# A change to a kernel

A Trainium2 kernel in raw Bass. Each change is traced through the code before it is run; then its result is given, and at the end why.

## The inputs

From the reference program:

~~~python
kernel_name = 'mk_adj_seq_d4_adj_r2_c84df9'
~~~

The reference program's inputs, by name, type and shape:

~~~text
x: float32 [8, 1024, 256]
adj: float32 [8, 1024, 1024]
L0_gnn_fc_w: float32 [256, 256]
L0_gnn_fc_b: float32 [256]
L0_gnn_q_w: float32 [1, 256]
L0_gnn_q_b: float32 [1]
L0_gnn_k_w: float32 [1, 256]
L0_gnn_k_b: float32 [1]
L1_gnn_Wq: float32 [256, 256]
L1_gnn_bq: float32 [256]
L1_gnn_Wk: float32 [256, 256]
L1_gnn_bk: float32 [256]
L1_gnn_Wc: float32 [256, 256]
L1_gnn_gamma: float32 [256]
L1_gnn_beta: float32 [256]
L2_gnn_Wq: float32 [256, 256]
L2_gnn_bq: float32 [256]
L2_gnn_Wk: float32 [256, 256]
L2_gnn_bk: float32 [256]
L2_gnn_Wv: float32 [256, 256]
L2_gnn_bv: float32 [256]
L2_gnn_Wo: float32 [256, 256]
L2_gnn_bo: float32 [256]
L2_gnn_gamma: float32 [256]
L2_gnn_beta: float32 [256]
L3_gnn_Wq: float32 [256, 256]
L3_gnn_bq: float32 [256]
L3_gnn_Wk: float32 [256, 256]
L3_gnn_bk: float32 [256]
L3_gnn_Wv: float32 [256, 256]
L3_gnn_bv: float32 [256]
L3_gnn_Wo: float32 [256, 256]
L3_gnn_bo: float32 [256]
L3_gnn_g1: float32 [256]
L3_gnn_b1: float32 [256]
L3_gnn_g2: float32 [256]
L3_gnn_b2: float32 [256]
L3_gnn_Wf1: float32 [256, 1024]
L3_gnn_bf1: float32 [1024]
L3_gnn_Wf2: float32 [1024, 256]
L3_gnn_bf2: float32 [256]
~~~

## The kernel

This version passes the check below. Parts that the changes do not touch are left out, as marked.

~~~python
from contextlib import ExitStack
import concourse.bass as bass
from concourse import mybir
F32 = mybir.dt.float32
BF16 = mybir.dt.bfloat16
ACT = mybir.ActivationFunctionType
ALU = mybir.AluOpType
AX = mybir.AxisListType
P = 128
N = 1024
D = 256
T = N // P
C = D // P
HALF = 512
H = 8
DK = D // H
FF = 4 * D
F = FF // P
AUG = 3 * DK + 1
LAG = 3
RING = 4
POOL_TILES = (0, 2, 3, 5, 7)
DVE_TILES = tuple(t for t in range(T) if t not in POOL_TILES)
EARLY_EXPS = (1, 2, 5, 6)
EARLY_MASKS = (3, 4, 6, 7)
EPS = 1e-5
AUG_DMAS = 6
AUG_COUNT = 16 * 2 * AUG_DMAS
LOWEST = -3.0e38
LINEAR = [
    ("y1_t", range(4), "AD"), ("q1", range(4), "AD"), ("v1", range(4), "AD"),
    ("y2_t", range(2), "AD"), ("q2.0", range(1), "D"), ("k2.0", range(1), "D"),
# ... lines 33 to 40 left out
PART_UNITS = [(0, 0, 0), (0, 1, 0), (0, 0, 1), (0, 1, 1), (1, 0, 0), (1, 0, 1), (1, 1, 0), (1, 1, 1)]
UPPER = ("proj0", "q2.1", "k2.1", "v2", "q3.1", "k3.1", "v3")
UNITS = [(name, i, owners[i % len(owners)]) for name, units, owners in LINEAR for i in units]
PLACE = {(name, i): at for at, (name, i, _) in enumerate(UNITS)}
N_LIN = len(UNITS)
N_ACT = sum(o == "A" for _, _, o in UNITS)
N_DVE = N_LIN - N_ACT
LIN_BANKS = 4
def bank_of(name, i):
    return PLACE[(name, i)] % LIN_BANKS + (LIN_BANKS if name in UPPER else 0)
CONSTS = 8
NORM_ORDER = [(0, 0, 0), (0, 1, 0), (0, 2, 0), (0, 0, 1), (0, 1, 1), (0, 3, 0), (0, 2, 1), (0, 3, 1),
              *((1, i, 1) for i in range(4))]
SCALED_AFTER = {(1, 0): 0, (2, 0): 1, (0, 1): 2, (2, 1): 3}
NORMS = T + len(NORM_ORDER)
DVE_STEPS = 127
DVE_STEPS_START = 10
def emptied_before(name, i):
    at = PLACE[(name, i)]
    a = sum(o == "A" for _, _, o in UNITS[:at])
    return a, at - a
def build(nc, a, out):
    B = out.shape[0]
    with ExitStack() as ctx:
        def sb(name, shape, dt=F32):
            return ctx.enter_context(nc.sbuf_tensor(name, shape, dt))
        def sem(name):
            return ctx.enter_context(nc.semaphore(name))
        ps = ctx.enter_context(nc.psum_tensor("ps", [P, 8, HALF], F32))
        flat = ps[:, :, :].rearrange("p b n -> p (b n)")
        x_in = sb("x_in", [P, T, D])
        y = sb("y", [P, T, D])
        y_t = sb("y_t", [P, C, N])
        o_t = y_t
        values = sb("values", [P, T, D])
        x_hat = values
        mask = sb("mask", [P, T, N])
        sums_t = sb("sums_t", [P, C, N])
        region_q = sb("region_q", [P, 4096])
        region_k = sb("region_k", [P, 4096])
        region_p = sb("region_p", [P, 4096])
        q_aug = region_q[:, :].bitcast(BF16).rearrange("p (h n) -> p h n", h=H)
        k_aug = region_k[:, :].bitcast(BF16).rearrange("p (h n) -> p h n", h=H)
        probs = region_p[:, :].rearrange("p (r n) -> p r n", r=RING)
        parts = [region_p[:, 0:2 * N].bitcast(BF16).rearrange("p (s n) -> p s n", s=4),
                 sums_t[:, :, :].rearrange("p c n -> p (c n)").bitcast(BF16).rearrange("p (s n) -> p s n", s=4)]
# ... lines 87 to 89 left out
        q_t = region_q[:, 0:C * N].rearrange("p (c n) -> p c n", c=C)
        scores = region_p[:, 0:3 * N].rearrange("p (r n) -> p r n", r=3)
        x_t = region_q[:, 0:C * N].rearrange("p (c n) -> p c n", c=C)
        slack = sums_t
        probs_t = region_k[:, 0:2 * N].rearrange("p (r t q) -> p r t q", r=2, t=T)
        hidden = [region_q[:, :].rearrange("p (f n) -> p f n", f=4),
                  region_k[:, :].rearrange("p (f n) -> p f n", f=4)]
        fcw = region_q[:, 0:C * D].rearrange("p (c n) -> p c n", c=C)
        bias_rep = region_q[:, 1024:1024 + 3 * C * P].rearrange("p (s c n) -> p s c n", s=3, c=C)
        v_head = [sb(f"v_head{i}", [P, T, 2 * DK]) for i in range(2)]
        o_raw = [sb(f"o_raw{i}", [P, HALF]) for i in range(2)]
        row_max = [sb(f"row_max{i}", [P, T]) for i in range(2)]
        row_max_bf = [sb(f"row_max_bf{i}", [P, T], BF16) for i in range(2)]
        max_rows = [sb(f"max_rows{i}", [T, P], BF16) for i in range(2)]
        w = {n: sb(f"w_{n}", [P, C, D + (n == "fc")]) for n in
             ("fc", "q1", "k1", "c1", "q2", "k2", "v2", "o2", "q3", "k3", "v3", "o3")}
        wf1 = sb("wf1", [P, C, FF])
        wf2 = sb("wf2", [P, F, D])
        rows = {n: sb(f"r_{n}", [P, D]) for n in
# ... lines 109 to 124 left out
        ones = sb("ones", [P, P])
# ... lines 126 to 149 left out
        const_made = sem("const_made")
# ... lines 151 to 160 left out
        act_emptied = sem("act_emptied")
# ... lines 162 to 183 left out
        max_done = sem("max_done")
        max_cast = sem("max_cast")
        rows_done = sem("rows_done")
        rows_taken = sem("rows_taken")
        max_row_in = [sem(f"max_row_in{i}") for i in range(2)]
        st_done = sem("st_done")
        exp_done = sem("exp_done")
        masked_dve = sem("masked_dve")
        masked_pool = sem("masked_pool")
        v_ready = sem("v_ready")
        pv_done = sem("pv_done")
        o_out = sem("o_out")
        o_moved = [sem(f"o_moved{i}") for i in range(2)]
        inverted = sem("inverted")
        o_normal = sem("o_normal")
        residual = sem("residual")
        passed = sem("passed")
        stats_ready = sem("stats_ready")
        var_ready = sem("var_ready")
# ... lines 203 to 206 left out
        shifted = sem("shifted")
        normal = sem("normal")
        ff2_done = sem("ff2_done")
        ff2_emptied = sem("ff2_emptied")
        stored = sem("stored")
        per_graph = [(x_loaded, 16), (ones_loaded, 16), (lin_done, PLACE[("x_t", 0)]),
                     (act_emptied, emptied_before("x_t", 0)[0]), (x_biased, 1), (dve_emptied, N_DVE),
                     (dve_step, DVE_STEPS - DVE_STEPS_START), (hi_ready, 8 * C), (nat_done, 2 * H * T),
                     (max_done, 2 * H * T), (st_done, 2 * H * 2 * T), (exp_done, 2 * H * 2 * T),
                     (masked_dve, 2 * H * len(DVE_TILES)), (masked_pool, 2 * H * len(POOL_TILES)),
                     (pv_done, 2 * H * T), (o_normal, 6), (inverted, 4), (residual, 3), (ff2_done, 4), (ff2_emptied, 4), (stored, 64)]
        per_graph += [(s, 32) for s in mask_loaded] + [(s, AUG_COUNT) for s in aug_loaded]
        per_graph += [(s, 16 * H) for s in max_row_in] + [(s, 64 * H) for s in o_moved]
        per_graph += [(s, T) for s in (pen_ready, mask_used, s_done, slack_done, leaky_done, t_dve, y_ready, g_ready,
                                       e_ready, g3_ready)]
        per_graph += [(s, 2 * T) for s in (s_ready, p_ready, t_done, t_act, av_done, av_taken, normal)]
        per_graph += [(s, 2 * H) for s in (max_cast, rows_done, rows_taken, v_ready, o_out)]
        per_graph += [(normal_y, 4), (scaled, 4), (shifted, 4), (power_done, len(NORM_ORDER))]
        per_graph += [(s, NORMS) for s in (stats_ready, var_ready, rstd_ready)]
        def norm_count(b, layer, i, k):
            return b * NORMS + T + NORM_ORDER.index((layer, i, k)) + 1
        def att(b, layer, h, per, c):
            pair, k = h
            return (b * (2 * H) + pair * 2) * per + (layer * H + k) * per + c
        FIRST = (0, 0)
        def ahead(head, n=1):
            pair, k = head
            return pair, k + n
        def rows_moved(b, layer, h, i):
            return att(b, layer, h, 32, -32 * i)
        def max_rows_in(b, layer, h, i):
            return att(b, layer, h, 8, -8 * i)
        def number(head):
            pair, k = head
            return pair * 2 + k
        def times(b, per):
            return b[0] * per + b[1] * per if isinstance(b, tuple) else b * per
        def wait_lin(eng, b, name, i):
            eng.wait_ge(lin_done, times(b, N_LIN) + PLACE[(name, i)] + 1)
        def wait_emptied(eng, b, name, i):
            na, nd = emptied_before(name, i)
            if UNITS[PLACE[(name, i)]][2] == "A":
                eng.wait_ge(act_emptied, times(b, N_ACT) + na + 1)
            else:
                eng.wait_ge(dve_emptied, times(b, N_DVE) + nd + 1)
        def wait_all_emptied(eng, b, name, n):
            na, nd = emptied_before(name, n - 1)
            last_a = UNITS[PLACE[(name, n - 1)]][2] == "A"
            eng.wait_ge(act_emptied, times(b, N_ACT) + na + last_a)
            eng.wait_ge(dve_emptied, times(b, N_DVE) + nd + (not last_a))
        setup_dmas, weight_dmas = [], []
        block = ctx.enter_context(nc.Block())
        @block.sync
        def _(sp):
            def load(dst, src, first=False):
                sp.dma_start(dst, src).then_inc(setup_in if first else weights_in, 16)
                (setup_dmas if first else weight_dmas).append(1)
            def tiled(name):
                return a[name].rearrange("(c p) n -> p c n", p=P)
            def load_row(key, name, first=False):
                load(rows[key][:, :], a[name].rearrange("(a n) -> a n", a=1).broadcast_to([P, D]), first)
            def load_x(at):
                sp.dma_start(x_in[:, :, :], a["x"][at].rearrange("(t p) d -> p t d", p=P)).then_inc(x_loaded, 16)
            def load_adjacency(at, t):
                sp.dma_start(mask[:, t, :], a["adj"][at, t * P:(t + 1) * P, :]).then_inc(mask_loaded[t], 16)
            load(fcw, tiled("L0_gnn_fc_w"), True)
            for key, name in (("q_w", "L0_gnn_q_w"), ("k_w", "L0_gnn_k_w"), ("fc_b", "L0_gnn_fc_b"),
# ... lines 274 to 298 left out
            load(bf1[:, :], a["L3_gnn_bf1_columns"])
            sp.wait_ge(const_made, CONSTS)
            def graph(b, last):
                for t in range(T):
# ... lines 303 to 307 left out
                for layer in range(2):
                    def max_row(h):
                        if h >= 2:
                            sp.wait_ge(max_row_in[h % 2], max_rows_in(b, layer, (0, h), h % 2))
                            sp.sem_inc(passed, 1)
                        sp.wait_ge(rows_taken, att(b, layer, (0, h), 1, 1))
                        sp.dma_start(q_aug[AUG - 1:AUG, h, :], max_rows[h % 2][:, :]).then_inc(max_row_in[h % 2], 16)
                    for g in range(C):
                        wait_emptied(sp, b, "k" + "23"[layer] + "." + str(g), 1)
                        q_high, q_low, k_high, k_low = (parts[g][:, s, :] for s in range(4))
                        for j in range(4):
                            for aug, stack in ((q_aug, (q_high, q_low, q_high)), (k_aug, (k_high, k_high, k_low))):
                                for r, part in enumerate(stack):
                                    sp.dma_start(aug[r * DK:(r + 1) * DK, 4 * g + j, :],
                                                 part[j * DK:(j + 1) * DK, :]).then_inc(aug_loaded[4 * g + j], 16)
                            if (g, j) == (1, 0):
                                max_row(0)
# ... lines 325 to 350 left out
        def _(pe):
# ... lines 352 to 371 left out
            def turn(name, i, group):
                bank = free_bank(name, i)
                for j in range(4):
                    t = 4 * (i // 2) + j
                    last = nc.tensor.transpose(ps[:, bank, j * P:(j + 1) * P],
                                               group[:, t, (i % 2) * P:(i % 2 + 1) * P], ident[:, :])
                last.then_inc(lin_done, 1)
            def free_bank(name, i):
                bank = bank_of(name, i)
                for before, j, _ in reversed(UNITS[:PLACE[(name, i)]]):
                    if bank_of(before, j) == bank:
                        wait_emptied(pe, graph[0], before, j)
                        return bank
                pe.wait_ge(act_emptied, times(graph[0], N_ACT))
                pe.wait_ge(dve_emptied, times(graph[0], N_DVE))
                return bank
            def nodes_by(name, i, lhs, rhs, tiles):
                bank = 4 + i if name == "ff2" else free_bank(name, i)
                for j in range(2):
                    t = 2 * i + j
                    for c in range(tiles):
                        last = nc.tensor.matmul(ps[:, bank, j * D:(j + 1) * D], lhs(c, t), rhs[:, c, :],
                                                start=(c == 0), stop=(c == tiles - 1))
                last.then_inc(ff2_done if name == "ff2" else lin_done, 1)
            def features_by(name, i, weight, half, m):
                bank = free_bank(name, i)
                for c in range(C):
                    last = nc.tensor.matmul(ps[:, bank, :], weight[:, c, m * P:(m + 1) * P],
                                            y_t[:, c, half * HALF:(half + 1) * HALF],
                                            start=(c == 0), stop=(c == C - 1))
                last.then_inc(lin_done, 1)
            def output_products(b, layer, name):
                def product(i, j, c):
                    return nc.tensor.matmul(ps[:, bank_of(name, i), j * D:(j + 1) * D], y_tile(c, 2 * i + j),
                                            w[name][:, c, :], start=(c == 0), stop=(c == C - 1))
# ... lines 407 to 416 left out
            def y_tile(c, t):
                return y_t[:, c, t * P:(t + 1) * P]
            def attend(b, layer, t):
# ... lines 420 to 429 left out
                if t > 0:
# ... lines 431 to 438 left out
                    last.then_inc(av_done, 1)
            def head(b, layer, h, i, scores_two_ahead, first=False):
                for t in range(T):
                    rows_now = t == 2 and (scores_two_ahead or i == 0)
                    if rows_now:
                        pe.wait_ge(exp_done, att(b, layer, h, 2 * T, 2 * t))
                        rows_of_maxima(b, layer, ahead(h), 1 - i)
                    if scores_two_ahead:
                        scores_for_maximum(b, layer, ahead(h, 2), t)
                    if t == 0:
                        pe.wait_ge(max_row_in[i], max_rows_in(b, layer, ahead(h, 2), i))
                    for c in range(2):
                        if c == 1 and rows_now:
                            pe.wait_ge(rows_taken, att(b, layer, ahead(h), 1, 1))
                        if c == 1 and first and t == 0:
                            pe.wait_ge(rows_taken, att(b, layer, h, 1, 1))
                        pe.wait_ge(exp_done, att(b, layer, h, 2 * T, 2 * t + c - 1))
                        for m in range(2):
                            last = nc.tensor.matmul(ps[64 * m:64 * m + 64, 4 + c, :],
                                                    k_aug[0:AUG, number(h), t * P + 64 * m:t * P + 64 * m + 64],
                                                    q_aug[0:AUG, number(h), c * HALF:(c + 1) * HALF],
                                                    start=True, stop=True)
                        last.then_inc(st_done, 1)
                    if t >= LAG:
                        with_values(b, layer, h, i, t - LAG)
                    elif not first:
                        with_values(b, layer, ahead(h, -1), 1 - i, T - LAG + t)
            def scores_for_maximum(b, layer, h, t, wait=True):
                if wait:
                    pe.wait_ge(max_done, att(b, layer, h, T, t - 1))
                for c in range(2):
                    for m in range(2):
                        last = nc.tensor.matmul(ps[64 * m:64 * m + 64, 2 * (t % 2) + c, :],
                                                q_aug[0:AUG - 1, number(h), t * P + 64 * m:t * P + 64 * m + 64],
                                                k_aug[0:AUG - 1, number(h), c * HALF:(c + 1) * HALF],
                                                start=True, stop=True)
                last.then_inc(nat_done, 1)
            def rows_of_maxima(b, layer, h, i):
                pe.wait_ge(max_cast, att(b, layer, h, 1, 1))
                nc.tensor.transpose(ps[0:T, 5, 0:P // 2].bitcast(BF16), row_max_bf[i][:, :],
                                    ident_bf[:, :]).then_inc(rows_done, 1)
            def with_values(b, layer, h, i, t):
                if t in DVE_TILES:
                    pe.wait_ge(masked_dve, att(b, layer, h, len(DVE_TILES), DVE_TILES.index(t) + 1))
                else:
                    pe.wait_ge(masked_pool, att(b, layer, h, len(POOL_TILES), POOL_TILES.index(t) + 1))
                if t == 0:
                    pe.wait_ge(v_ready, att(b, layer, h, 1, 1))
                    pe.wait_ge(o_out, att(b, layer, h, 1, -1))
                for c in range(2):
                    last = nc.tensor.matmul(ps[64 * c:64 * c + 64, 6 + i, :], v_head[i][:, t, :],
                                            probs[:, t % RING, c * HALF:(c + 1) * HALF],
                                            start=(t == 0), stop=(t == T - 1))
                last.then_inc(pv_done, 1)
            def head_loaded(b, layer, h):
                pe.wait_ge(aug_loaded[h], b * AUG_COUNT + 16 * AUG_DMAS * (layer + 1))
            def heads(b, layer, v):
                head_loaded(b, layer, 0)
                for t in range(T):
                    scores_for_maximum(b, layer, FIRST, t, t >= 2)
# ... lines 499 to 522 left out
            def next_keys(b):
                graph[0] = b
                pe.wait_ge(x_loaded, b * 16 + 32)
                for i in range(4):
                    turn("x_t", i, x_in)
                wait_all_emptied(pe, b, "x_t", 4)
                for i in range(2):
                    bank = free_bank("key0", i)
                    for c in range(C):
                        last = nc.tensor.matmul(ps[:, bank, :], key_w[:, c, :], x_t[:, c, i * HALF:(i + 1) * HALF],
                                                start=(c == 0), stop=(c == C - 1))
                    last.then_inc(lin_done, 1)
            def next_values(b):
                for t in range(T):
                    bank = free_bank("proj0", t)
                    for c in range(C):
                        last = nc.tensor.matmul(ps[:, bank, 0:D + 1], x_t[:, c, t * P:(t + 1) * P], w["fc"][:, c, :],
                                                start=(c == 0), stop=(c == C - 1))
                    last.then_inc(lin_done, 1)
# ... lines 542 to 632 left out
        def _(act):
            def empty_copy(b, name, i, dst):
                wait_lin(act, b, name, i)
                nc.scalar.copy(dst, ps[:, bank_of(name, i), :]).then_inc(act_emptied, 1)
            def empty(b, name, i, dst, func=ACT.Identity, bias=0.0, scale=1.0):
                wait_lin(act, b, name, i)
                nc.scalar.activation(dst, ps[:, bank_of(name, i), :], func, bias=bias,
                                     scale=scale).then_inc(act_emptied, 1)
            def empty_turn(b, name, half):
                dst = y_t[:, 0, half * HALF:(half + 1) * HALF]
                if name == "y2_t":
                    empty_copy(b, name, 2 * half, dst)
                else:
                    k = {"y3_t": "1", "h_t": "2"}[name]
                    empty(b, name, 2 * half, dst, bias=cols["b" + k][:, 0:1], scale=cols["g" + k][:, 0:1])
            def copy_probs(b, layer, t):
                base = b * 2 * T + layer * T
                act.wait_ge(t_done, base + t + 1)
                act.wait_ge(av_done, base + (t - 1 if t >= 2 else 0))
                n = 1 if layer else 2
                nc.scalar.copy(probs_t[:, t % 2, 0:4 * n, :].rearrange("p t q -> p (t q)"),
                               flat[:, 4 * HALF:(4 + n) * HALF]).then_inc(t_act, 1)
            def adjacency_exp(b, t):
                if t >= 2:
                    act.wait_ge(g3_ready, b * T + t - 1)
                nc.scalar.activation(mask_exp[:, t % 2, :], mask[:, t, :], ACT.Exp, bias=minus_ones[:, 0:1],
                                     scale=2.0).then_inc(e_ready, 1)
            def head(b, layer, h, i, first=False, final=False, exps=()):
                for t in range(T):
                    if t == 2 and not final:
                        take_rows(b, layer, ahead(h), 1 - i)
                    for c in range(2):
                        act.wait_ge(st_done, att(b, layer, h, 2 * T, 2 * t + c + 1))
                        if c == 0:
                            act.wait_ge(pv_done, att(b, layer, h, T, t - RING + 1))
                        nc.scalar.activation(probs[:, t % RING, c * HALF:(c + 1) * HALF], ps[:, 4 + c, :], ACT.Exp,
                                             scale=DK ** -0.5).then_inc(exp_done, 1)
                    if t == LAG and not first:
                        take_sums(b, layer, ahead(h, -1), 1 - i)
                    if t in exps:
                        adjacency_exp(b, exps.index(t))
            def take_rows(b, layer, h, i):
                act.wait_ge(rows_done, att(b, layer, h, 1, 1))
                act.wait_ge(max_row_in[i], max_rows_in(b, layer, h, i))
                nc.scalar.copy(max_rows[i][:, :], ps[0:T, 5, 0:P // 2].bitcast(BF16)).then_inc(rows_taken, 1)
            def take_sums(b, layer, h, i):
                act.wait_ge(pv_done, att(b, layer, h, T, T))
                act.wait_ge(o_moved[i], rows_moved(b, layer, h, i))
                nc.scalar.copy(o_raw[i][:, :], ps[:, 6 + i, :]).then_inc(o_out, 1)
            act.wait_ge(const_made, CONSTS)
            def slack_of(b, t):
                act.wait_ge(s_ready, times(b, 2 * T) + t + 1)
                nc.scalar.activation(slack[:, t % 2, :], scores[:, t % 3, :], ACT.Identity,
                                     bias=slack_q[:, t:t + 1], scale=0.01).then_inc(slack_done, 1)
            def exp_of(b, t):
                act.wait_ge(leaky_done, times(b, T) + t + 1)
                nc.scalar.activation(scores[:, t % 3, :], scores[:, t % 3, :], ACT.Exp,
                                     bias=neg_top[:, t:t + 1], accum_out=denom[:, t:t + 1]).then_inc(p_ready, 1)
            def layer0_start(b):
                for t in range(2):
                    slack_of(b, t)
                exp_of(b, 0)
                slack_of(b, 2)
            def layer0(b):
                for t in range(T):
                    copy_probs(b, 0, t)
                    if t + 1 < T:
                        exp_of(b, t + 1)
                    if t + 3 < T:
                        slack_of(b, t + 3)
            def next_keys(b):
                for i in range(4):
                    empty_copy(b, "x_t", i, x_t[:, i % 2, i // 2 * HALF:(i // 2 + 1) * HALF])
                for i in range(2):
                    empty(b, "key0", i, key_row[:, i * HALF:(i + 1) * HALF], bias=qk_const[:, 1:2])
            def next_values(b, tiles):
                for t in tiles:
                    wait_lin(act, b, "proj0", t)
                    bank = bank_of("proj0", t)
                    nc.scalar.copy(values0[:, t, :], ps[:, bank, 0:D])
                    nc.scalar.activation(q_n[:, t:t + 1], ps[:, bank, D:D + 1], ACT.Identity,
                                         bias=qk_const[:, 0:1]).then_inc(act_emptied, 1)
            def whole(b, final):
                layer0(b)
# ... lines 717 to 722 left out
                for t in range(T + 1):
                    if t < T:
                        act.wait_ge(s_ready, b * 2 * T + T + t + 1)
                        s = scores[:, t % 3, :]
                        nc.scalar.activation(s, s, ACT.Exp, bias=neg_top[:, t:t + 1], scale=D ** -0.5,
# ... lines 728 to 730 left out
                for layer in range(2):
                    n = "23"[layer]
                    if layer == 0:
                        empty_turn(b, "y2_t", 0)
                    for u, (g, q_or_k, half) in enumerate(PART_UNITS):
                        if u == 2:
                            empty_turn(b, "y" + n + "_t", 1)
                        name = "qk"[q_or_k] + n
                        wait_lin(act, b, f"{name}.{g}", half)
                        nc.scalar.activation(parts[g][:, 2 * q_or_k, half * HALF:(half + 1) * HALF],
                                             ps[:, bank_of(f"{name}.{g}", half), :], ACT.Identity,
                                             bias=cols["b" + name][:, g:g + 1]).then_inc(hi_ready, 1)
                    for i in range(4):
                        empty_copy(b, "v" + n, i, values[:, 2 * i:2 * i + 2, :].rearrange("p t d -> p (t d)"))
                    take_rows(b, layer, FIRST, 0)
                    for h in range(2):
                        head(b, layer, (0, h), h, h == 0)
                    with act.Fori(1, H // 2 - 1) as pair:
                        for i in range(2):
                            head(b, layer, (pair, i), i)
                    for h in range(H - 2, H):
                        head(b, layer, (0, h), h % 2, final=h == H - 1,
                             exps=EARLY_EXPS if layer == 0 and h == H - 1 else ())
# ... lines 754 to 759 left out
                    for place, (at, i, k) in enumerate(NORM_ORDER):
                        if at == layer:
                            act.wait_ge(rstd_ready, norm_count(b, layer, i, k))
                            for t in (2 * i, 2 * i + 1):
                                last = nc.scalar.activation((y, x_hat)[k][:, t, :], y[:, t, :], ACT.Identity,
# ... lines 765 to 782 left out
            next_values(0, range(T))
            wait_emptied(act, 0, "proj0", T - 1)
            act.sem_inc(act_emptied, N_ACT - emptied_before("proj0", T - 1)[0] - 1)
            layer0_start(1)
            act.wait_ge(weights_in, 16 * len(weight_dmas))
            act.wait_ge(folded, C + 3)
            with act.Fori(1, B) as b:
                whole(b, False)
            whole(B, True)
        @block.vector
        def _(dve):
# ... lines 794 to 797 left out
            def then(ins):
                steps[0] += 1
                ins.then_inc(dve_step, 1)
                dve.wait_ge(dve_step, body[0] * DVE_STEPS + steps[0])
            def row(name, n):
                return rows[name][:, :].rearrange("p (a d) -> p a d", a=1).broadcast_to([P, n, D])
            def unit(name, i):
                wait_lin(dve, graph[0], name, i)
                return ps[:, bank_of(name, i), :]
            def empty_turn(name, half):
                dst = y_t[:, 1, half * HALF:(half + 1) * HALF]
                if name == "y2_t":
                    nc.vector.tensor_copy(dst, unit(name, 2 * half + 1)).then_inc(dve_emptied, 1)
                else:
                    k = {"y3_t": "1", "h_t": "2"}[name]
                    nc.vector.tensor_scalar(dst, unit(name, 2 * half + 1), cols["g" + k][:, 1:2],
                                            cols["b" + k][:, 1:2], ALU.mult, ALU.add).then_inc(dve_emptied, 1)
            def copy_probs(b, t):
                base = b * 2 * T + T
                dve.wait_ge(t_done, base + t + 1)
                dve.wait_ge(av_done, base + (t - 1 if t >= 2 else 0))
                nc.vector.tensor_copy(probs_t[:, t % 2, 4:8, :].rearrange("p t q -> p (t q)"), ps[:, 5, :])\
                  .then_inc(t_dve, 1)
            def variances(tiles, negate=False):
                for t in tiles:
                    last = nc.vector.bn_stats(stats[:, t, :], y[:, t, :])
# ... lines 824 to 833 left out
                nc.vector.tensor_scalar(var_eps[:, tiles[0]:tiles[-1] + 1], mean_var[:, tiles[0]:tiles[-1] + 1, 1],
                                        EPS, None, ALU.add).then_inc(var_ready, 1)
            def normalize(tiles, dst, behind):
                dve.wait_ge(rstd_ready, graph[0] * NORMS + norms[0] - behind + 1)
                for t in tiles:
                    last = nc.vector.tensor_scalar(dst[:, t, :], y[:, t, :], mean_var[:, t, 0:1], rstd[:, t:t + 1],
                                                   ALU.subtract, ALU.mult)
                then(last)
            def heads_moved(b, layer, g):
                for i in range(2):
                    dve.wait_ge(o_moved[i], rows_moved(b, layer, (0, 4 * g + 4 + i), i))
            def invert_sums(g, cut):
                return nc.vector.reciprocal(sums_t[:, g, cut], sums_t[:, g, cut])
            def make_mask3(b, t):
                dve.wait_ge(e_ready, b * T + t + 1)
                if t in DVE_TILES:
                    dve.wait_ge(masked_dve, att(b, 0, (0, H - 1), len(DVE_TILES), DVE_TILES.index(t) + 1))
                else:
                    dve.wait_ge(masked_pool, att(b, 0, (0, H - 1), len(POOL_TILES), POOL_TILES.index(t) + 1))
                nc.vector.scalar_tensor_tensor(mask[:, t, :], mask[:, t, :], 1.0 / 3.0, mask_exp[:, t % 2, :],
                                               ALU.add, ALU.mult).then_inc(g3_ready, 1)
            def head(b, layer, h, i, maxima_two_ahead, spare=None):
                for t in range(T):
                    if maxima_two_ahead:
                        maximum(b, layer, ahead(h, 2), i, t)
                    if t in DVE_TILES:
                        dve.wait_ge(exp_done, att(b, layer, h, 2 * T, 2 * t + 2))
                        p = probs[:, t % RING, :]
                        nc.vector.tensor_tensor(p, p, mask[:, t, :], ALU.mult).then_inc(masked_dve, 1)
                    if spare is not None:
                        spare(t)
                if maxima_two_ahead:
                    cast_maxima(b, layer, ahead(h, 2), i)
            def maximum(b, layer, h, i, t):
                dve.wait_ge(nat_done, att(b, layer, h, T, t + 1))
                nc.vector.tensor_reduce(row_max[i][:, t:t + 1], flat[:, (t % 2) * N:(t % 2 + 1) * N], AX.X, ALU.max)\
                  .then_inc(max_done, 1)
            def cast_maxima(b, layer, h, i):
                dve.wait_ge(max_done, att(b, layer, h, T, T))
                nc.vector.tensor_copy(row_max_bf[i][:, :], row_max[i][:, :]).then_inc(max_cast, 1)
            nc.vector.memset(ones[:, :], 1.0).then_inc(setup_dve, 1)
            nc.vector.memset(minus_one[:, :], -1.0).then_inc(const_made, 1)
            for i in range(2):
                last = nc.vector.memset(v_head[i][:, :, :], 1.0)
            last.then_inc(const_made, 1)
            nc.vector.memset(minus_ones[:, :], -1.0).then_inc(const_made, 1)
            nc.vector.memset(minus_half[:, :], -0.5).then_inc(const_made, 1)
            dve.wait_ge(setup_dve, 1)
            dve.wait_ge(setup_in, 16 * len(setup_dmas))
            for i, key in enumerate(("fc_b", "bv2", "bv3")):
                for c in range(C):
                    nc.vector.tensor_scalar(bias_rep[:, i, c, :], ones[:, :], cols[key][:, c:c + 1], None, ALU.mult)\
                      .then_inc(setup_dve, 1)
            dve.wait_ge(setup_mm, 1)
# ... lines 888 to 894 left out
            for i, key in enumerate(("bo2", "bo3")):
                nc.vector.tensor_tensor(rows[key][:, :], rows[key][:, :], ps[:, 4 + i, 0:D], ALU.add)\
                  .then_inc(const_made, 1)
            dve.wait_ge(const_made, CONSTS)
            def masked_top(b, t):
                s = scores[:, t % 3, :]
                dve.wait_ge(pen_ready, times(b, T) + t + 1)
                dve.sem_inc(passed, 1)
                then(nc.vector.tensor_tensor_reduce(s, s, key_row[:, :], 1.0, LOWEST, ALU.add, ALU.max,
                                                    top[:, t:t + 1]))
                then(nc.vector.tensor_scalar(top2[:, t:t + 1], top[:, t:t + 1], q_n[:, t:t + 1], None, ALU.add))
                then(nc.vector.scalar_tensor_tensor(top[:, t:t + 1], top2[:, t:t + 1], 0.01, top2[:, t:t + 1],
                                                    ALU.mult, ALU.max))
                nc.vector.tensor_scalar(neg_top[:, t:t + 1], top[:, t:t + 1], -1.0, None, ALU.mult)\
                  .then_inc(s_ready, 1)
            def leaky(b, t):
                s = scores[:, t % 3, :]
                dve.wait_ge(slack_done, times(b, T) + t + 1)
                nc.vector.scalar_tensor_tensor(s, s, q_n[:, t:t + 1], slack[:, t % 2, :], ALU.add, ALU.max)\
                  .then_inc(leaky_done, 1)
# ... lines 915 to 929 left out
            def start(b, before):
                wait_all_emptied(dve, before, "proj0", T)
                then(nc.vector.tensor_scalar(slack_q[:, :], q_n[:, :], 0.01, None, ALU.mult))
                masked_top(b, 0)
                masked_top(b, 1)
                leaky(b, 0)
                masked_top(b, 2)
# ... lines 937 to 1018 left out
                    def invert_quarter(t):
                        if t % 2:
                            quarter = invert_sums(0, slice(t // 2 * D, (t // 2 + 1) * D))
                            if t == T - 1:
                                then(quarter)
                    def make_early_mask(t):
                        if t in EARLY_MASKS:
                            make_mask3(b, EARLY_MASKS.index(t))
# ... lines 1027 to 1067 left out
            assert steps[0] == DVE_STEPS, steps[0]
            dve.wait_ge(weights_in, 16 * len(weight_dmas))
            for f in range(C):
                nc.vector.tensor_scalar(bk1_rep[:, f, :], ones[:, :], cols["bk1"][:, f:f + 1], None, ALU.mult)\
# ... lines 1072 to 1083 left out
        def _(pool):
            for s, per in per_graph:
                pool.sem_inc(s, per)
            nc.gpsimd.memset(ident[:, :], 0.0).then_inc(ident_made, 1)
            nc.gpsimd.memset(ident_bf[:, :], 0.0).then_inc(ident_made, 1)
            pool.wait_ge(ident_made, 2)
            for m in (ident, ident_bf):
                nc.gpsimd.affine_select(out=m[:, :], in_=m[:, :], compare_op=ALU.not_equal, fill=1.0, base=0,
                                        pattern=[[-1, P]], channel_multiplier=1).then_inc(const_made, 1)
            def copy_values(b, layer, h, i):
                pool.wait_ge(pv_done, att(b, layer, h, T, -T))
                pool.sem_inc(passed, 1)
                nc.gpsimd.tensor_copy(v_head[i][:, :, 0:DK], values[:, :, bass.ds(number(h) * DK, DK)]).then_inc(v_ready, 1)
            def head(b, layer, h, i, last=False):
                for t in POOL_TILES:
                    pool.wait_ge(exp_done, att(b, layer, h, 2 * T, 2 * t + 2))
                    p = probs[:, t % RING, :]
                    nc.gpsimd.tensor_tensor(p, p, mask[:, t, :], ALU.mult).then_inc(masked_pool, 1)
                    if t == POOL_TILES[1] and not last:
                        copy_values(b, layer, ahead(h), 1 - i)
            pool.wait_ge(const_made, CONSTS)
            norms = [0]
            def inverse_deviation(b, tiles):
                norms[0] += 1
                pool.wait_ge(var_ready, b * NORMS + norms[0])
                cut = slice(tiles[0], tiles[-1] + 1)
                power = nc.gpsimd.tensor_tensor(rstd[:, cut], var_eps[:, cut], minus_half[:, cut], ALU.pow)
                if norms[0] <= T:
                    power.then_inc(rstd_ready, 1)
                else:
                    power.then_inc(power_done, 1)
                    pool.wait_ge(power_done, b * len(NORM_ORDER) + norms[0] - T)
                    nc.gpsimd.tensor_tensor(shift[:, cut], neg_mean[:, cut], rstd[:, cut], ALU.mult)\
                      .then_inc(rstd_ready, 1)
            def penalties(b, tiles):
                for t in tiles:
                    pool.wait_ge(mask_loaded[t], times(b, 32) + 16)
                    if t >= 3:
                        pool.wait_ge(t_done, times(b, 2 * T) + t - 2)
                    elif t == 0:
                        pool.wait_ge(pv_done, times(b, 2 * H * T))
                    pool.sem_inc(passed, 1)
                    nc.gpsimd.tensor_scalar(scores[:, t % 3, :], mask[:, t, :], -1.0, 1e9, ALU.add, ALU.mult)\
                      .then_inc(pen_ready, 1)
            def add_bias(b, before):
                wait_lin(pool, before, "x_t", 3)
                nc.gpsimd.tensor_tensor(x_in[:, :, :], x_in[:, :, :],
                                        rows["fc_b"][:, :].rearrange("p (a d) -> p a d", a=1)
                                        .broadcast_to([P, T, D]), ALU.add).then_inc(x_biased, 1)
            def whole(b, final):
                norms[0] = 0
                penalties(b, range(3, T))
                for t in range(T):
                    inverse_deviation(b, range(t, t + 1))
                for layer in range(2):
                    wait_all_emptied(pool, b, ("v2", "v3")[layer], 4)
                    copy_values(b, layer, FIRST, 0)
                    nc.gpsimd.tensor_tensor(y[:, :, :], y[:, :, :],
                                            rows[("bo2", "bo3")[layer]][:, :].rearrange("p (a d) -> p a d", a=1)
                                            .broadcast_to([P, T, D]), ALU.add).then_inc(residual, 1)
                    if layer == 0:
                        pool.wait_ge(g_ready, b * T + T)
                    for h in range(2):
                        head(b, layer, (0, h), h)
                    with pool.Fori(1, H // 2 - 1) as pair:
                        for i in range(2):
                            head(b, layer, (pair, i), i)
                    for h in range(H - 2, H):
                        head(b, layer, (0, h), h % 2, h == H - 1)
                    for half in range(2):
                        pool.wait_ge(inverted, b * 4 + layer * 2 + half + 1)
                        cut = slice(half * HALF, (half + 1) * HALF)
                        nc.gpsimd.tensor_tensor(o_t[:, 1, cut], o_t[:, 1, cut], sums_t[:, 1, cut], ALU.mult)\
                          .then_inc(o_normal, 1)
                    for at, i, k in NORM_ORDER:
                        if at == layer:
                            inverse_deviation(b, range(2 * i, 2 * i + 2))
                            if layer == 0 and (i, k) in SCALED_AFTER:
                                u = SCALED_AFTER[(i, k)]
                                part = y[:, 2 * u:2 * u + 2, :]
                                pool.wait_ge(scaled, b * 4 + u + 1)
                                nc.gpsimd.tensor_tensor(part, part,
                                                        rows["beta2"][:, :].rearrange("p (a d) -> p a d", a=1)
                                                        .broadcast_to([P, 2, D]), ALU.add).then_inc(shifted, 1)
                pool.wait_ge(normal, b * 2 * T + 2 * T)
                nc.gpsimd.tensor_tensor(y[:, :, :], y[:, :, :],
                                        rows["bf2"][:, :].rearrange("p (a d) -> p a d", a=1)
                                        .broadcast_to([P, T, D]), ALU.add).then_inc(residual, 1)
                if not final:
                    penalties((b, 1), range(3))
                    add_bias((b, 1), b)
            penalties(1, range(3))
            add_bias(1, 0)
            pool.wait_ge(weights_in, 16 * len(weight_dmas))
            with pool.Fori(1, B) as b:
                whole(b, False)
            whole(B, True)
LAYOUTS = {"L0_fc_wT": "L0_gnn_fc_w", "L2_WqT": "L2_gnn_Wq", "L2_WkT": "L2_gnn_Wk", "L2_WvT": "L2_gnn_Wv",
           "L2_WoT": "L2_gnn_Wo", "L1_WqT": "L1_gnn_Wq", "L1_WkT": "L1_gnn_Wk"}
COLUMNS = ("L0_gnn_q_w", "L0_gnn_k_w", "L0_gnn_fc_b", "L1_gnn_bq", "L1_gnn_bk", "L2_gnn_bq", "L2_gnn_bk", "L2_gnn_bv",
           "L3_gnn_bq", "L3_gnn_bk", "L3_gnn_bv", "L3_gnn_g1", "L3_gnn_b1", "L3_gnn_g2", "L3_gnn_b2", "L3_gnn_bf1")
UNUSED = ("L1_gnn_Wq", "L1_gnn_Wk", "L2_gnn_Wq", "L2_gnn_Wk", "L2_gnn_Wv", "L2_gnn_Wo", *(n for n in COLUMNS if n != "L0_gnn_fc_b"))
def kernel(**inputs):
# ... lines 1187 to 1198 left out
    aps = {name: nc.dram_tensor(f"in_{name}", x.shape, mybir.dt.from_np(x.dtype), kind="ExternalInput").ap()
           for name, x in arrays.items()}
    shape = arrays["x"].shape
    result = nc.dram_tensor("result", shape, F32, kind="ExternalOutput").ap()
# ... lines 1203 to 1206 left out
~~~

## The check

Each version is built for the chip and then run in the instruction-level simulator with its race detector on. The run must end, and the outputs must be finite and agree with the reference within bounds. A version can fail by a data race, a semaphore race, a deadlock, NaN or inf, wrong values, a read of memory that it has not written, or a refusal by the build. The simulator fills memory that was never written with NaN and refuses most reads of bytes that still belong to an earlier tile. The race detector takes semaphore waits and drains, with what follows from them, as order. Queue order serves between TensorE's matmuls and transposes, except in the row-tile case below; on another engine it does not order a compute instruction's write after an earlier compute instruction's read, whatever the distance. It also counts as data races, when nothing orders them, two engines on one PSUM bank and 32-partition quadrant, reads included; two matmuls from different row tiles of one tiling mode into one bank and quadrant; and two Pool instructions in which different Q7 cores both read or both write the same 16 partitions, the cores being counted from each operand's start partition. A wait on an engine's compute instruction covers its earlier compute instructions. Most reads of SBUF or PSUM bytes last written under another tensor's name are refused, padding included.

## Change 1, to the kernel above

~~~diff
--- before.py
+++ after.py
@@ -19,8 +19,14 @@
 AUG = 3 * DK + 1
 LAG = 3
 RING = 4
-POOL_TILES = (0, 2, 3, 5, 7)
-DVE_TILES = tuple(t for t in range(T) if t not in POOL_TILES)
+POOL_TILES = {h: (0, 2, 3, 5, 7) for h in range(H - 2)}
+POOL_TILES[H - 2] = (1, 3, 5, 7)
+POOL_TILES[H - 1] = (1, 3, 5)
+DVE_TILES = {h: tuple(t for t in range(T) if t not in POOL_TILES[h]) for h in range(H)}
+POOL_MASKS = sum(len(POOL_TILES[h]) for h in range(H))
+DVE_MASKS = sum(len(DVE_TILES[h]) for h in range(H))
+def masks_before(tiles, h, t):
+    return sum(len(tiles[g]) for g in range(h)) + tiles[h].index(t)
 EARLY_EXPS = (1, 2, 5, 6)
 EARLY_MASKS = (3, 4, 6, 7)
 EPS = 1e-5
@@ -48,7 +54,7 @@
 LIN_BANKS = 4
 def bank_of(name, i):
     return PLACE[(name, i)] % LIN_BANKS + (LIN_BANKS if name in UPPER else 0)
-CONSTS = 8
+CONSTS = 7
 NORM_ORDER = [(0, 0, 0), (0, 1, 0), (0, 2, 0), (0, 0, 1), (0, 1, 1), (0, 3, 0), (0, 2, 1), (0, 3, 1),
               *((1, i, 1) for i in range(4))]
 SCALED_AFTER = {(1, 0): 0, (2, 0): 1, (0, 1): 2, (2, 1): 3}
@@ -72,8 +78,10 @@
         y = sb("y", [P, T, D])
         y_t = sb("y_t", [P, C, N])
         o_t = y_t
-        values = sb("values", [P, T, D])
+        shelf = sb("shelf", [P, T * H * 2 * DK])
+        values = shelf[:, 0:T * D].rearrange("p (t d) -> p t d", t=T)
         x_hat = values
+        head_values = shelf[:, :].rearrange("p (n k) -> p n k", n=T * H)
         mask = sb("mask", [P, T, N])
         sums_t = sb("sums_t", [P, C, N])
         region_q = sb("region_q", [P, 4096])
@@ -96,7 +104,6 @@
                   region_k[:, :].rearrange("p (f n) -> p f n", f=4)]
         fcw = region_q[:, 0:C * D].rearrange("p (c n) -> p c n", c=C)
         bias_rep = region_q[:, 1024:1024 + 3 * C * P].rearrange("p (s c n) -> p s c n", s=3, c=C)
-        v_head = [sb(f"v_head{i}", [P, T, 2 * DK]) for i in range(2)]
         o_raw = [sb(f"o_raw{i}", [P, HALF]) for i in range(2)]
         row_max = [sb(f"row_max{i}", [P, T]) for i in range(2)]
         row_max_bf = [sb(f"row_max_bf{i}", [P, T], BF16) for i in range(2)]
@@ -190,7 +197,6 @@
         exp_done = sem("exp_done")
         masked_dve = sem("masked_dve")
         masked_pool = sem("masked_pool")
-        v_ready = sem("v_ready")
         pv_done = sem("pv_done")
         o_out = sem("o_out")
         o_moved = [sem(f"o_moved{i}") for i in range(2)]
@@ -213,14 +219,14 @@
                      (act_emptied, emptied_before("x_t", 0)[0]), (x_biased, 1), (dve_emptied, N_DVE),
                      (dve_step, DVE_STEPS - DVE_STEPS_START), (hi_ready, 8 * C), (nat_done, 2 * H * T),
                      (max_done, 2 * H * T), (st_done, 2 * H * 2 * T), (exp_done, 2 * H * 2 * T),
-                     (masked_dve, 2 * H * len(DVE_TILES)), (masked_pool, 2 * H * len(POOL_TILES)),
+                     (masked_dve, 2 * DVE_MASKS), (masked_pool, 2 * POOL_MASKS),
                      (pv_done, 2 * H * T), (o_normal, 6), (inverted, 4), (residual, 3), (ff2_done, 4), (ff2_emptied, 4), (stored, 64)]
         per_graph += [(s, 32) for s in mask_loaded] + [(s, AUG_COUNT) for s in aug_loaded]
         per_graph += [(s, 16 * H) for s in max_row_in] + [(s, 64 * H) for s in o_moved]
         per_graph += [(s, T) for s in (pen_ready, mask_used, s_done, slack_done, leaky_done, t_dve, y_ready, g_ready,
                                        e_ready, g3_ready)]
         per_graph += [(s, 2 * T) for s in (s_ready, p_ready, t_done, t_act, av_done, av_taken, normal)]
-        per_graph += [(s, 2 * H) for s in (max_cast, rows_done, rows_taken, v_ready, o_out)]
+        per_graph += [(s, 2 * H) for s in (max_cast, rows_done, rows_taken, o_out)]
         per_graph += [(normal_y, 4), (scaled, 4), (shifted, 4), (power_done, len(NORM_ORDER))]
         per_graph += [(s, NORMS) for s in (stats_ready, var_ready, rstd_ready)]
         def norm_count(b, layer, i, k):
@@ -239,6 +245,11 @@
         def number(head):
             pair, k = head
             return pair * 2 + k
+        def wait_masked(eng, b, layer, h, t):
+            if t in DVE_TILES[h]:
+                eng.wait_ge(masked_dve, (b * 2 + layer) * DVE_MASKS + masks_before(DVE_TILES, h, t) + 1)
+            else:
+                eng.wait_ge(masked_pool, (b * 2 + layer) * POOL_MASKS + masks_before(POOL_TILES, h, t) + 1)
         def times(b, per):
             return b[0] * per + b[1] * per if isinstance(b, tuple) else b * per
         def wait_lin(eng, b, name, i):
@@ -478,15 +489,13 @@
                 nc.tensor.transpose(ps[0:T, 5, 0:P // 2].bitcast(BF16), row_max_bf[i][:, :],
                                     ident_bf[:, :]).then_inc(rows_done, 1)
             def with_values(b, layer, h, i, t):
-                if t in DVE_TILES:
-                    pe.wait_ge(masked_dve, att(b, layer, h, len(DVE_TILES), DVE_TILES.index(t) + 1))
-                else:
-                    pe.wait_ge(masked_pool, att(b, layer, h, len(POOL_TILES), POOL_TILES.index(t) + 1))
+                wait_masked(pe, b, layer, number(h), t)
                 if t == 0:
-                    pe.wait_ge(v_ready, att(b, layer, h, 1, 1))
                     pe.wait_ge(o_out, att(b, layer, h, 1, -1))
+                at = (t * H + number(h)) * 2 * DK
+                values_and_one = shelf[:, at:at + 2 * DK]
                 for c in range(2):
-                    last = nc.tensor.matmul(ps[64 * c:64 * c + 64, 6 + i, :], v_head[i][:, t, :],
+                    last = nc.tensor.matmul(ps[64 * c:64 * c + 64, 6 + i, :], values_and_one,
                                             probs[:, t % RING, c * HALF:(c + 1) * HALF],
                                             start=(t == 0), stop=(t == T - 1))
                 last.then_inc(pv_done, 1)
@@ -740,8 +749,14 @@
                         nc.scalar.activation(parts[g][:, 2 * q_or_k, half * HALF:(half + 1) * HALF],
                                              ps[:, bank_of(f"{name}.{g}", half), :], ACT.Identity,
                                              bias=cols["b" + name][:, g:g + 1]).then_inc(hi_ready, 1)
+                    wait_lin(act, b, "v" + n, 0)
+                    nc.scalar.copy(head_values[:, :, DK:2 * DK], ones[:, 0:DK].rearrange("p (n k) -> p n k", n=1)
+                                   .broadcast_to([P, T * H, DK]))
                     for i in range(4):
-                        empty_copy(b, "v" + n, i, values[:, 2 * i:2 * i + 2, :].rearrange("p t d -> p (t d)"))
+                        wait_lin(act, b, "v" + n, i)
+                        nc.scalar.copy(head_values[:, 2 * H * i:2 * H * (i + 1), 0:DK],
+                                       ps[:, bank_of("v" + n, i), :].rearrange("p (n k) -> p n k", n=2 * H))\
+                          .then_inc(act_emptied, 1)
                     take_rows(b, layer, FIRST, 0)
                     for h in range(2):
                         head(b, layer, (0, h), h, h == 0)
@@ -846,17 +861,14 @@
                 return nc.vector.reciprocal(sums_t[:, g, cut], sums_t[:, g, cut])
             def make_mask3(b, t):
                 dve.wait_ge(e_ready, b * T + t + 1)
-                if t in DVE_TILES:
-                    dve.wait_ge(masked_dve, att(b, 0, (0, H - 1), len(DVE_TILES), DVE_TILES.index(t) + 1))
-                else:
-                    dve.wait_ge(masked_pool, att(b, 0, (0, H - 1), len(POOL_TILES), POOL_TILES.index(t) + 1))
+                wait_masked(dve, b, 0, H - 1, t)
                 nc.vector.scalar_tensor_tensor(mask[:, t, :], mask[:, t, :], 1.0 / 3.0, mask_exp[:, t % 2, :],
                                                ALU.add, ALU.mult).then_inc(g3_ready, 1)
             def head(b, layer, h, i, maxima_two_ahead, spare=None):
                 for t in range(T):
                     if maxima_two_ahead:
                         maximum(b, layer, ahead(h, 2), i, t)
-                    if t in DVE_TILES:
+                    if t in DVE_TILES[h[1]]:
                         dve.wait_ge(exp_done, att(b, layer, h, 2 * T, 2 * t + 2))
                         p = probs[:, t % RING, :]
                         nc.vector.tensor_tensor(p, p, mask[:, t, :], ALU.mult).then_inc(masked_dve, 1)
@@ -873,9 +885,6 @@
                 nc.vector.tensor_copy(row_max_bf[i][:, :], row_max[i][:, :]).then_inc(max_cast, 1)
             nc.vector.memset(ones[:, :], 1.0).then_inc(setup_dve, 1)
             nc.vector.memset(minus_one[:, :], -1.0).then_inc(const_made, 1)
-            for i in range(2):
-                last = nc.vector.memset(v_head[i][:, :, :], 1.0)
-            last.then_inc(const_made, 1)
             nc.vector.memset(minus_ones[:, :], -1.0).then_inc(const_made, 1)
             nc.vector.memset(minus_half[:, :], -0.5).then_inc(const_made, 1)
             dve.wait_ge(setup_dve, 1)
@@ -1090,17 +1099,11 @@
             for m in (ident, ident_bf):
                 nc.gpsimd.affine_select(out=m[:, :], in_=m[:, :], compare_op=ALU.not_equal, fill=1.0, base=0,
                                         pattern=[[-1, P]], channel_multiplier=1).then_inc(const_made, 1)
-            def copy_values(b, layer, h, i):
-                pool.wait_ge(pv_done, att(b, layer, h, T, -T))
-                pool.sem_inc(passed, 1)
-                nc.gpsimd.tensor_copy(v_head[i][:, :, 0:DK], values[:, :, bass.ds(number(h) * DK, DK)]).then_inc(v_ready, 1)
-            def head(b, layer, h, i, last=False):
-                for t in POOL_TILES:
+            def head(b, layer, h):
+                for t in POOL_TILES[h[1]]:
                     pool.wait_ge(exp_done, att(b, layer, h, 2 * T, 2 * t + 2))
                     p = probs[:, t % RING, :]
                     nc.gpsimd.tensor_tensor(p, p, mask[:, t, :], ALU.mult).then_inc(masked_pool, 1)
-                    if t == POOL_TILES[1] and not last:
-                        copy_values(b, layer, ahead(h), 1 - i)
             pool.wait_ge(const_made, CONSTS)
             norms = [0]
             def inverse_deviation(b, tiles):
@@ -1137,19 +1140,18 @@
                     inverse_deviation(b, range(t, t + 1))
                 for layer in range(2):
                     wait_all_emptied(pool, b, ("v2", "v3")[layer], 4)
-                    copy_values(b, layer, FIRST, 0)
                     nc.gpsimd.tensor_tensor(y[:, :, :], y[:, :, :],
                                             rows[("bo2", "bo3")[layer]][:, :].rearrange("p (a d) -> p a d", a=1)
                                             .broadcast_to([P, T, D]), ALU.add).then_inc(residual, 1)
                     if layer == 0:
                         pool.wait_ge(g_ready, b * T + T)
                     for h in range(2):
-                        head(b, layer, (0, h), h)
+                        head(b, layer, (0, h))
                     with pool.Fori(1, H // 2 - 1) as pair:
                         for i in range(2):
-                            head(b, layer, (pair, i), i)
+                            head(b, layer, (pair, i))
                     for h in range(H - 2, H):
-                        head(b, layer, (0, h), h % 2, h == H - 1)
+                        head(b, layer, (0, h))
                     for half in range(2):
                         pool.wait_ge(inverted, b * 4 + layer * 2 + half + 1)
                         cut = slice(half * HALF, (half + 1) * HALF)
~~~

### Trace

1. The hunks, in order.
 - Constants: `POOL_TILES`/`DVE_TILES` become dicts by head; `POOL_MASKS`, `DVE_MASKS`, `masks_before` are new.
 - `CONSTS` goes from 8 to 7.
 - `shelf` [P, 4096] replaces `values`; `values` and `x_hat` view its first 2048 columns, `head_values` views all of it.
 - `v_head` and `v_ready` go; the `per_graph` totals of the mask semaphores change.
 - `wait_masked` is new, used by PE `with_values` and DVE `make_mask3`.
 - PE's stationary operand is `shelf[:, at:at + 2 * DK]`.
 - ACT writes ones and values into `head_values`.
 - DVE's head loop uses `DVE_TILES[h[1]]`; the `v_head` memset goes.
 - Pool loses `copy_values` and uses `POOL_TILES[h[1]]`.

2. Mask counts. Pool: six heads of 5, then 4, then 3, so `POOL_MASKS` = 37. DVE: six of 3, then 4 and 5, so 27. Together they make 64 = H*T. Pool seeds 54 and 74 per graph, and at b=1 layer 0 the base is 2*27 or 2*37. Head 0 tile 0 waits `masked_pool` >= 75; the last head's tile 7 waits `masked_dve` >= 54 + 22 + 4 + 1 = 81, which is 54 + 27. Layer 1 starts at 81. Sums and bases agree with increments made in queue order by one engine each.

3. Do dictionary keys stay Python integers? Pool calls `head(b, layer, (pair, i))` in its Fori, so `h[1]` is 0 or 1, both with the five-tile list; the static heads are (0, h), so `h[1]` is 0, 1, 6, 7. DVE uses the same form. `make_mask3` passes H - 1. PE passes `number(h)`: were `pair` a register there, `DVE_TILES[h]` would fail. PE's calling loop is left out (heads), so this cannot be decided outright. The printed hint is `head_loaded`, which indexes the Python list `aug_loaded[h]` per head and needs plain integers; that points to an unrolled PE loop. Then `at` is also an integer and its slice is static. No fault is shown here.

4. `CONSTS`: the remaining increments are minus_one, minus_ones, minus_half, two rows for bo2/bo3, and two affine_selects. That is 7. The old list had one more, `v_head`, so the printed lines account for the old 8 too.

5. Layout. PSUM unit i of v2 holds node tiles 2i, 2i+1, each 256 columns = 8 heads × 32. Split with n=16, entry j*8+h lands at `head_values[16i + j*8 + h]`, which is t*8+h for t = 2i+j. PE reads at (t*8+h)*64, 64 columns: 32 values, then 32 ones, as `v_head` held. For t=7, h=7, at = 4032, ending at 4096, the end of the shelf. Correct and within bounds.

6. Operand rules. ACT reads PSUM fp32 or a broadcast SBUF row of `ones`, and writes SBUF with a step of 64 floats per block; 3-D patterns are fine. `ones` comes from a DVE memset before DVE's `const_made` increments, and ACT waits for CONSTS first. The matmul's stationary is 64 contiguous fp32 columns over 128 partitions, as before.

7. Is PE's read of the shelf ordered after ACT's writes, now that `v_ready` is gone? The ones copy carries no increment. ACT's first `exp_done` of the layer follows the ones copy and all four value copies on its queue. DVE or Pool waits on `exp_done` before masking, and PE waits on that mask through `wait_masked`. A wait on an engine's compute instruction covers its earlier compute instructions, so RAW holds for every head. The same chain keeps PE's first write of banks 6 and 7 behind ACT's v2/v3 evacuations there.

8. Is ACT's overwrite safe against earlier shelf readers? The ones copy touches the whole shelf after only `wait_lin(act, b, "v" + n, 0)`. PE reads of `values` in the layer-1 attention, and of the previous `head_values`, were issued earlier on PE; the Trainium skill's TensorE page says matmuls start and complete in program order, so the v unit's lin_done covers them. For `x_hat` before layer 1, ACT has already waited for every `PART_UNITS` entry, half 1 included. Those products need y3_t, so its transposes are done, and so is DVE's emptying of them. Writing all tiles at unit 0 rather than unit i thus opens nothing on the printed lines.

9. Is an `x_hat` write able to hit `head_values` while PE reads them? They share columns 0..2047, where `v_head` formerly separated them. ACT's x_hat write waits `rstd_ready`, from Pool after `var_ready`, from DVE statistics of y. That y includes the output projection over both feature groups, hence all eight heads, and PE issues it after the pv matmuls. The waits of the projection are left out (output_products), but PE's queue order and DVE's wait on the projection's products carry the order.

10. Mask overwrite by `make_mask3`. Tile 0 of the last head is now DVE's, so its wait is on `masked_dve`; Pool read mask tile 0 in heads 0..5. Is that read ordered? DVE's mask of head 7 tile 0 waited on its exp; ACT there waited `pv_done` for -3, meaning head 6 through tile 4; PE had passed `masked_pool` for all of head 5. Tile 2 closes likewise. Tile 7, read by Pool in head 6, is overwritten only after exps that waited for pv of head 7. Tiles 1, 3, 5 wait on Pool's head 7 masks, behind the same chain from DVE's earlier reads.

11. Deadlock through early masks. At DVE t=3, 4, 6, 7 it makes masks 0, 1, 2, 3. Mask 0 needs DVE's tile 0, mask 2 needs tile 2: both already issued. Masks 1 and 3 need Pool tiles 1 and 3, which wait only on exps. ACT's exps come at t=1, 2, 5, 6; that at t=5 needs g3 of mask 0 (DVE t=3), that at t=6 needs mask 1 (DVE t=4). DVE at t=4 needs exp 4, already issued by ACT. ACT tile 7 needs pv through tile 3, masked by then. No cycle.

12. Removed waits: Pool loses `pv_done` at -T, which guarded `v_head`, no longer existing. Pool's `y` update keeps `wait_all_emptied`; its masks keep `exp_done`; `penalties` keeps its own `pv_done`. Reload of `mask` for the next graph has its waits left out (graph); if they hang on pv, PE's mask waits cover both engines.

13. Space: the shelf adds 8 KiB and `v_head` frees 4 KiB, so growth is 4 KiB per partition. The total cannot be formed, since many buffers are left out.

14. Weighing: the riskiest new access is PE's direct read of the shelf, closed by `exp_done` through `wait_masked`. The residual risks are the PE loop's form and the unseen space total; neither is shown to fail. The forecast is a pass.

Verdict before the run: it passes the check (chance of passing: 79 in 100).

### Result

The version passed the check. It also gave the right result on a Trainium2 chip.

## Why change 1 passed

A near version read memory that it had not written, or went out of bounds:

~~~text
RuntimeError: Attempt to read data for sbuf tensor shelf (id: 9) accessed memory that's partially uninitialized
~~~

From that version to this one:

~~~diff
--- before.py
+++ after.py
@@ -751,6 +751,6 @@
                                              bias=cols["b" + name][:, g:g + 1]).then_inc(hi_ready, 1)
                     wait_lin(act, b, "v" + n, 0)
-                    nc.scalar.activation(head_values[:, :, DK:2 * DK], head_values[:, :, DK:2 * DK], ACT.Identity,
-                                         bias=1.0, scale=0.0)
+                    nc.scalar.copy(head_values[:, :, DK:2 * DK], ones[:, 0:DK].rearrange("p (n k) -> p n k", n=1)
+                                   .broadcast_to([P, T * H, DK]))
                     for i in range(4):
                         wait_lin(act, b, "v" + n, i)
~~~

The riskiest part is the ones half of each head's block. PE's stationary operand `shelf[:, at:at + 2 * DK]` holds 32 values and then 32 ones. With the `v_head` memset gone, only ACT writes those ones.

The copy takes them from `ones[:, 0:DK]`. DVE's memset of `ones` comes before its last `const_made` increments, and ACT waits `CONSTS` first. PE cannot read early: masking waits `exp_done`, ACT's exps follow the shelf writes on its queue, and `wait_masked` holds PE. The check's rule that a wait on an engine's compute instruction covers its earlier compute instructions closes this.

The near version differs only in the instruction that makes the ones. Its `activation` read `head_values[:, :, DK:2 * DK]`, the columns it was meant to create, with `scale=0.0`. The message names `shelf` as "partially uninitialized"; it does not name the instruction, likely this one in the first layer. The deciding rule comes from the check and the message: multiplying a float operand by zero still reads it. By the ScalarE page the affine is an fma on the input, so a NaN would survive zero scale; no chip run of that version is shown.

The trace in hindsight. The forecast was right. Step 6 decided it: it names the writer of `ones` and the `CONSTS` wait, so the copy's source is already written, which the source of the near version's activation was not; step 7 carries the order on to PE. The recount agrees: 37 and 27 masks per layer, waits of 75 and 81, seven constants, shelf end 4096, 4 KiB of growth.

Steps 3, 9, 12 and 13 leaned on left-out lines (heads, output_products, graph, the other buffers), and step 8's claim about other readers of `x_hat` does too. The pass settles that the build takes PE's head numbers and that the space suffices. The chip gave the right result as well.

To carry over. When a change drops a memset and fills a constant part of a buffer another way, check that the new instruction's source is already written: an operation with scale 0 on a float input still reads that input.
